# A change to a kernel

A Trainium2 kernel in raw Bass. Each change is traced through the code before it is run; then its result is given, and at the end why.

## The inputs

From the reference program:

~~~python
kernel_name = 'mk_recurrent_d1_jaxref_r8_d7aa6b'
~~~

The reference program's inputs, by name, type and shape:

~~~text
L0_attn_x: float32 [16, 512, 128]
L0_attn_conv_w: float32 [128, 1, 4]
L0_attn_conv_b: float32 [128]
L0_attn_W_r: float32 [128, 128]
L0_attn_b_r: float32 [128]
L0_attn_W_i: float32 [128, 128]
L0_attn_b_i: float32 [128]
L0_attn_log_a: float32 [128]
L0_attn_W_out: float32 [128, 128]
L0_attn_gamma: float32 [128]
L0_ffn_wqkv: float32 [2, 128, 1536]
L0_ffn_q_scale: float32 [2, 64]
L0_ffn_k_scale: float32 [2, 64]
L0_ffn_wo: float32 [2, 512, 128]
L0_ffn_ln_g: float32 [2, 128]
L0_ffn_ln_b: float32 [2, 128]
L0_ffn_w1: float32 [2, 128, 682]
L0_ffn_b1: float32 [2, 682]
L0_ffn_w2: float32 [2, 341, 128]
L0_ffn_b2: float32 [2, 128]
~~~

## The kernel

This version passes the check below.

~~~python
from contextlib import ExitStack
import numpy as np
import concourse.bass as bass
from concourse import mybir
F32 = mybir.dt.float32
BF16 = mybir.dt.bfloat16
ALU = mybir.AluOpType
ACT = mybir.ActivationFunctionType
AX = mybir.AxisListType.X
NB, L, D = 16, 512, 128
TPB = L // 128
NT = NB * TPB
DEPTH, HEADS, DH, WIN = 2, 8, 64, 64
INNER = HEADS * DH
HID = 341
CH = [(0, 128), (128, 128), (256, 85)]
LN_EPS = 1e-5
RMS_EPS = 1e-6
LN2 = 0.6931471805599453
class Queue:
    def __init__(self, sem):
        self.sem, self.items, self.count, self.seen, self.last = sem, [], 0, {}, None
    def wait(self, *toks):
        for t in toks:
            if t is not None and self.seen.get(id(t[0]), 0) < t[1]:
                self.seen[id(t[0])] = t[1]
                self.items.append(lambda e, t=t: e.wait_ge(t[0], t[1]))
    def put(self, ins):
        self.items.append(ins)
    def run(self, ins, *waits):
        self.wait(*waits)
        self.count += 1
        self.last = (self.sem, self.count)
        self.items.append(lambda e: ins(e).then_inc(self.sem, 1))
        return self.last
    def emit(self, e):
        for i in self.items:
            i(e)
class Dma:
    def __init__(self, sem):
        self.sem, self.count = sem, 0
    def start(self, q, out, in_, *waits):
        q.wait(*waits)
        self.count += 16
        q.put(lambda e: e.dma_start(out, in_).then_inc(self.sem, 16))
        return (self.sem, self.count)
def mm(out, lhsT, rhs, start=True, stop=True):
    return lambda e: e.matmul(out, lhsT, rhs, start=start, stop=stop, skip_group_check=True)
def tr(out, in_, ident):
    return lambda e: e.transpose(out, in_, ident)
def act(out, in_, f, **kw):
    return lambda e: e.activation(out, in_, f, **kw)
def tt(out, a, b, op):
    return lambda e: e.tensor_tensor(out, a, b, op)
def ts(out, a, s1, s2, op0, op1=None):
    if op1 is None:
        return lambda e: e.tensor_scalar(out, a, s1, None, op0)
    return lambda e: e.tensor_scalar(out, a, s1, s2, op0, op1)
def stt(out, a, s, b, op0, op1):
    return lambda e: e.scalar_tensor_tensor(out, a, s, b, op0, op1)
def cp(out, a):
    return lambda e: e.tensor_copy(out, a)
def zero(out, v=0.0):
    return lambda e: e.memset(out, v)
def program(nc, d, out):
    ctx = ExitStack()
    with ctx:
        def sb(name, shape, dt=F32):
            return ctx.enter_context(nc.sbuf_tensor(name, shape, dt))
        def sem(name):
            return ctx.enter_context(nc.semaphore(name))
        pe, sc, ve, po, sp = (Queue(sem(n)) for n in ("s_pe", "s_act", "s_dve", "s_pool", "s_sp"))
        X = sb("X", [128, NB * L])
        A = sb("A", [128, NB * L])
        B = sb("B", [128, NB * L])
        wqkv = sb("wqkv", [128, DEPTH, 3 * INNER])
        wo = sb("wo", [128, DEPTH, 4, 128])
        w1 = sb("w1", [128, DEPTH, 2 * HID])
        w2 = sb("w2", [128, DEPTH, 3, 128])
        wr = sb("wr", [128, 3, 128])
        tabl = sb("tabl", [128, 2, TPB, 2, DH])
        qks = sb("qks", [128, 2, DEPTH, 2, DH])
        cols = sb("cols", [128, 32])
        gam = sb("gam", [128, 128])
        idf = sb("idf", [128, 128])
        idb = sb("idb", [128, 128], BF16)
        avg = sb("avg", [128, 128])
        mask = sb("mask", [128, 2, 512], BF16)
        cst = sb("cst", [128, 8])
        ab = sb("ab", [128, 16])
        st = sb("st", [128, 4, 6])
        mv = sb("mv", [128, NT, 2])
        rst = sb("rst", [128, NT])
        ss = sb("ss", [128, 16])
        rr = sb("rr", [128, 16])
        nm = sb("nm", [128, 8])
        den = sb("den", [128, 8])
        rden = sb("rden", [128, 8])
        t1 = sb("t1", [128, 1024])
        t3 = sb("t3", [128, 1024])
        t2 = sb("t2", [128, 1024])
        P = sb("P", [128, 8, 128])
        PT = sb("PT", [128, 8, 128])
        qbd = sb("qbd", [128, 8, 128])
        kT = sb("kT", [128, 4, 64 + L])
        Vn = sb("Vn", [128, TPB, INNER])
        Vs = sb("Vs", [128, TPB, INNER])
        oT = sb("oT", [128, 4, L])
        hT = sb("hT", [128, 2, L])
        h2 = sb("h2", [128, L])
        sq = sb("sq", [128, L])
        rsd = sb("rsd", [128, L])
        ps = ctx.enter_context(nc.psum_tensor("ps", [128, 8, 512], F32))
        CB, BR, BI, LA, CW = (cols[:, i:i + 1] for i in range(5))
        cw = [cols[:, 4 + j:5 + j] for j in range(4)]
        def lcol(l, j):
            return cols[:, 8 + 9 * l + j:9 + 9 * l + j]
        one, eps_ln, eps_rms, ln2x8 = (cst[:, i:i + 1] for i in range(4))
        ld = Dma(sem("s_ld"))
        lw = Dma(sem("s_lw"))
        lt = Dma(sem("s_tab"))
        ring = [Dma(sem(f"s_x{i}")) for i in range(4)]
        xt = [t1[:, 0:512], t1[:, 512:1024], t2[:, 0:512], t2[:, 512:1024]]
        xd = d["x"].rearrange("b (t p) d -> b p t d", p=128)
        od = out.rearrange("b (t p) d -> b p t d", p=128)
        def load_x(b, *waits):
            return ring[b % 4].start(sp, xt[b % 4].rearrange("p (t d) -> p t d", t=TPB), xd[b], *waits)
        xtok = {}
        for b in range(4):
            xtok[b] = load_x(b)
        for t_, n in ((cols, "cols"), (idf, "idf"), (wr, "wr")):
            small = ld.start(sp, t_[:], d[n])
        for t_, n in ((wqkv, "wqkv"), (idb, "idb"), (mask, "mask"), (avg, "avg"), (wo, "wo"),
                      (w1, "w1"), (w2, "w2")):
            big = lw.start(sp, t_[:], d[n])
        big = lw.start(sp, gam[:], d["gamma"].partition_broadcast(128))
        for i, n in enumerate(("q_scale", "k_scale")):
            flat = d[n].rearrange("l e -> (l e)")
            big = lw.start(sp, qks[:, i, :, 0, :], d[n].partition_broadcast(128))
            big = lw.start(sp, qks[:, i, :, 1, 0:32], d[n][:, 32:64].partition_broadcast(128))
            big = lw.start(sp, qks[:, i, :, 1, 32:64], d[n][:, 0:32].partition_broadcast(128))
        for i, v in enumerate((1.0, LN_EPS, RMS_EPS, 8 * LN2)):
            ve.run(zero(cst[:, i:i + 1], v))
        ve.run(zero(qbd[:]))
        ve.run(zero(kT[:, :, 0:64]))
        ve.run(zero(Vs[0:64, 0, :]))
        ve.run(zero(hT[64:128, :, 0:1]))
        consts = ve.run(zero(h2[64:128, 0:1]))
        def barrier():
            toks = [q.last for q in (pe, sc, ve, po) if q.last]
            for q in (pe, sc, ve, po, sp):
                q.wait(*toks)
        sc.put(lambda e: e.preload_act_table_set("natural_log_exp_and_others"))
        sc.wait(consts)
        xn = [A[:, 0:512], A[:, 512:1024]]
        xn_free = {}
        for b in range(NB):
            xb = xt[b % 4].rearrange("p (t d) -> p t d", t=TPB)
            ve.wait(xtok[b])
            for t in range(TPB):
                k = ve.run(lambda e, t=t, xb=xb: e.bn_stats(st[:, t, :], xb[:, t, :]))
            ve.wait(k)
            for t in range(TPB):
                k = ve.run(lambda e, t=t, b=b: e.bn_aggr(mv[:, b * TPB + t, :], st[:, t, :]))
            r4 = rst[:, b * TPB:(b + 1) * TPB]
            k = sc.run(act(r4, mv[:, b * TPB:(b + 1) * TPB, 1], ACT.Ln, bias=eps_ln), k)
            k = sc.run(act(r4, r4, ACT.Exp, scale=-0.5), k)
            ve.wait(k, xn_free.get(b - 2))
            for t in range(TPB):
                n = b * TPB + t
                k = ve.run(ts(xn[b % 2][:, t * 128:(t + 1) * 128], xb[:, t, :], mv[:, n, 0:1], rst[:, n:n + 1],
                              ALU.subtract, ALU.mult))
            if b + 4 < NB:
                xtok[b + 4] = load_x(b + 4, k)
            pe.wait(k, small, xn_free.get(("ps", b - 2)))
            for t in range(TPB):
                k = pe.run(tr(ps[:, b % 2, t * 128:(t + 1) * 128], xn[b % 2][:, t * 128:(t + 1) * 128], idf[:]))
            xn_free[b] = k
            xn_free["ps", b] = sc.run(act(X[:, b * L:(b + 1) * L], ps[:, b % 2, :], ACT.Copy), k)
        barrier()
        ax, ez, u, dd, lnu, ru, la8 = (ab[:, i:i + 1] for i in range(7))
        nx, mx = ab[:, 7:8], ab[:, 8:9]
        k = ve.run(ts(nx, LA, -1.0, None, ALU.mult), small)
        k = ve.run(tt(ax, LA, nx, ALU.max), k)
        k = sc.run(act(ez, ax, ACT.Exp, scale=-1.0), k)
        k = ve.run(ts(u, ez, 1.0, None, ALU.add), k)
        k2 = sc.run(act(lnu, u, ACT.Ln), k)
        k = ve.run(ts(dd, u, -1.0, None, ALU.add), k)
        k = ve.run(tt(dd, ez, dd, ALU.subtract), k)
        ve.run(ts(mx, nx, 0.0, None, ALU.max))
        k = ve.run(lambda e: e.reciprocal(ru, u), k)
        k = ve.run(stt(dd, dd, ru, lnu, ALU.mult, ALU.add), k, k2)
        k = ve.run(tt(dd, dd, mx, ALU.add), k)
        la = ve.run(ts(la8, dd, -8.0, None, ALU.mult), k)
        xc = [t1[:, 0:512], t1[:, 512:1024]]
        it = [t2[:, 0:512], t2[:, 512:1024]]
        free = {}
        for b in range(NB):
            x = X[:, b * L:(b + 1) * L]
            y = xc[b % 2]
            k = ve.run(ts(y, x, cw[3], CB, ALU.mult, ALU.add), free.get(("pe", b - 2)))
            for s in (1, 2, 3):
                k = ve.run(stt(y[:, s:], x[:, :L - s], cw[3 - s], y[:, s:], ALU.mult, ALU.add), k)
            p0, p1 = 2 * (b % 2), 2 * (b % 2) + 1
            k1 = pe.run(mm(ps[:, p0, :], wr[:, 0, :], y), k, free.get(("r", b - 2)))
            k2 = pe.run(mm(ps[:, p1, :], wr[:, 1, :], y), free.get(("i", b - 2)))
            free["pe", b] = k2
            free["r", b] = sc.run(act(A[:, b * L:(b + 1) * L], ps[:, p0, :], ACT.Sigmoid, bias=BR), k1)
            k = sc.run(act(it[b % 2], ps[:, p1, :], ACT.Sigmoid, bias=BI), k2, free.get(("dv", b - 2)))
            free["i", b] = k
            free["dv", b] = ve.run(tt(B[:, b * L:(b + 1) * L], it[b % 2], y, ALU.mult), k)
        barrier()
        sc.put(lambda e: e.preload_act_table_set("natural_log_exp_and_others"))
        ea = {}
        for b in range(NB):
            a = A[:, b * L:(b + 1) * L]
            ea[b] = sc.run(act(a, a, ACT.Exp, scale=la8), la)
        w4 = [t1[:, 0:512], t1[:, 512:1024], t2[:, 0:512], t2[:, 512:1024]]
        sr, hs = {}, {}
        for b in range(NB):
            a, w = A[:, b * L:(b + 1) * L], w4[b % 4]
            k = po.run(tt(w, a, a, ALU.mult), ea[b], hs.get(("w", b - 4)))
            k = ve.run(ts(w, w, 1.0, -1.0, ALU.min, ALU.mult), k)
            k = sc.run(act(w, w, ACT.Sqrt, bias=one), k)
            bb = B[:, b * L:(b + 1) * L]
            k = ve.run(tt(bb, bb, w, ALU.mult), k)
            hs["w", b] = k
            hs[b] = ve.run(lambda e, a=a, bb=bb: e.tensor_tensor_scan(a, a, bb, 0.0, ALU.mult, ALU.add), k)
        barrier()
        sc.put(lambda e: e.preload_act_table_set("natural_log_exp_and_others"))
        free = {}
        for b in range(NB):
            a, w, bk = A[:, b * L:(b + 1) * L], w4[b % 4], b % 4
            pe.wait(hs[b], free.get(b - 4))
            for t in range(TPB):
                k = pe.run(mm(ps[:, bk, t * 128:(t + 1) * 128], a[:, t * 128:(t + 1) * 128], wr[:, 2, :]))
            k = sc.run(act(w, ps[:, bk, :], ACT.Square), k, free.get(("w", b - 4)))
            r4 = rst[:, b * TPB:(b + 1) * TPB]
            k = ve.run(lambda e, w=w, r4=r4: e.tensor_reduce(r4, w.rearrange("p (t d) -> p t d", t=TPB), AX, ALU.add), k)
            free["w", b] = k
            k = sc.run(act(r4, r4, ACT.Ln, scale=1.0 / D, bias=eps_rms), k)
            k = sc.run(act(r4, r4, ACT.Exp, scale=-0.5), k)
            ve.wait(k, big)
            for t in range(TPB):
                k = ve.run(stt(a[:, t * 128:(t + 1) * 128], ps[:, bk, t * 128:(t + 1) * 128],
                               rst[:, b * TPB + t:b * TPB + t + 1], gam[:], ALU.mult, ALU.mult))
            free[b] = k
        barrier()
        vs_lo = [Dma(sem(f"s_vl{t}")) for t in range(TPB)]
        vs_hi = [Dma(sem(f"s_vh{t}")) for t in range(TPB)]
        for l in range(DEPTH):
            sc.put(lambda e: e.preload_act_table_set("natural_log_exp_and_others"))
            tb = lt.start(sp, tabl[:], d["tab"])
            for i in range(2):
                for s in range(2):
                    k = ve.run(tt(tabl[:, i, :, s, :], tabl[:, i, :, s, :],
                                  qks[:, i, l, s, :].unsqueeze(1).to_broadcast([128, TPB, DH]), ALU.mult), big, tb)
            tabk = k
            T = {}
            tq = [t1, t3]
            def shift_in(b):
                x = X[:, b * L:(b + 1) * L]
                h = hT[:, b % 2, :]
                free = T.get(("vm", 4 * b - 5))
                ve.run(cp(h[0:64, :], x[0:64, :]), free, T.get(("x", b)))
                T["h", b] = ve.run(cp(h[64:128, 1:L], x[64:128, 0:L - 1]))
            def turn_qk(i):
                c0 = tq[i % 2][:]
                pe.wait(T["tn", i], T.get(("PT", i - 1)))
                for bank in (5, 6):
                    for c in range(4):
                        m = 4 * (bank - 5) + c
                        k = pe.run(tr(ps[:, bank, c * 128:(c + 1) * 128], c0[:, m * 128:(m + 1) * 128], idf[:]))
                    T["tp", i, bank] = k
                T["tqk", i] = k
            def keep_qk(i):
                t = i % TPB
                src = ps[:, 5, :].rearrange("p (g q) -> p g q", q=64)
                sc.run(act(qbd[0:64, :, 0:64], src[0:64], ACT.Copy), T["tp", i, 5], T.get(("sim", i - 1)))
                sc.run(act(qbd[64:128, :, 64:128], src[64:128], ACT.Copy))
                T["qk", i] = sc.run(act(kT[:, :, 64 + t * 128:64 + (t + 1) * 128],
                                        ps[:, 6, :].rearrange("p (c q) -> p c q", c=4), ACT.Copy), T["tp", i, 6])
            def qk_proj(i):
                b, t = divmod(i, TPB)
                h = hT[:, b % 2, t * 128:(t + 1) * 128]
                pe.wait(T["h", b], T.get(("t2", i - 1)), big)
                for n in range(2):
                    k = pe.run(mm(ps[:, n, :], h, wqkv[:, l, n * 512:(n + 1) * 512]))
                T["qkv", i] = k
            def square(i):
                s2 = t2[:].rearrange("p (h e) -> p h e", e=DH)
                s16 = ps[:, 0:2, :].rearrange("p i (h e) -> p (i h) e", e=DH)
                k = sc.run(act(s2, s16, ACT.Square), T["qkv", i], T.get(("add", i - 1)))
                k = ve.run(lambda e: e.tensor_reduce(ss[:], s2, AX, ALU.add), k, T.get(("rr", i - 1)))
                T["ss", i] = ve.run(ts(ss[:], ss[:], 1e-24, None, ALU.max), k)
            def rotate(i):
                t = i % TPB
                r1 = tq[i % 2]
                qk = ps[:, 0:2, :].rearrange("p i (h e) -> p i h e", e=DH)
                o1 = r1[:].rearrange("p (i h e) -> p i h e", i=2, e=DH)
                o2 = t2[:].rearrange("p (i h e) -> p i h e", i=2, e=DH)
                C = tabl[:, :, t, 0, :].unsqueeze(2).to_broadcast([128, 2, HEADS, DH])
                S = tabl[:, :, t, 1, :]
                ve.run(tt(o1, qk, C, ALU.mult), tabk, T.get(("tqk", i - 2)))
                for s in range(2):
                    k = ve.run(tt(o2[:, :, :, 32 * s:32 * s + 32], qk[:, :, :, 32 - 32 * s:64 - 32 * s],
                                  S[:, :, 32 * s:32 * s + 32].unsqueeze(2).to_broadcast([128, 2, HEADS, 32]), ALU.mult))
                T["t2", i] = k
                T["add", i] = po.run(tt(r1[:], r1[:], t2[:], ALU.add), k)
            def v_proj(i):
                b, t = divmod(i, TPB)
                h = hT[:, b % 2, t * 128:(t + 1) * 128]
                pe.wait(T["h", b], T.get(("v", i - 1)))
                T["vm", i] = pe.run(mm(ps[:, 2, :], h, wqkv[:, l, 1024:1536]))
            def keep_v(i):
                t = i % TPB
                T["v", i] = sc.run(act(Vn[:, t, :], ps[:, 2, :], ACT.Copy), T["vm", i], T.get(("av", i - 4)),
                                   T.get(("vs", i - 4)), T.get(("vslo", i - 3)))
                shift_v(i)
            def shift_v(i):
                t = i % TPB
                if t > 0:
                    T["vslo", i] = vs_lo[t].start(sp, Vs[0:64, t, :], Vn[64:128, t - 1, :], T["v", i], T.get(("av", i - 4)))
                T["vs", i] = vs_hi[t].start(sp, Vs[64:128, t, :], Vn[0:64, t, :], T["v", i], T.get(("av", i - 4)))
            def norm_rt(i):
                k = sc.run(act(rr[:], ss[:], ACT.Ln, scale=65536.0), T["ss", i], T.get(("tn", i - 1)))
                T["rr", i] = sc.run(act(rr[:], rr[:], ACT.Exp, scale=-0.5, bias=ln2x8), k)
            def scale_qk(i):
                v = tq[i % 2][:].rearrange("p (h e) -> p h e", e=DH)
                T["tn", i] = po.run(tt(v, v, rr[:].unsqueeze(2).to_broadcast([128, 16, DH]), ALU.mult),
                                    T["add", i], T["rr", i])
            def turn_p(i):
                pe.wait(T["pn", i], T.get(("qk", i + 1)))
                for g in range(8):
                    k = pe.run(tr(ps[:, 5 + g // 4, (g % 4) * 128:(g % 4 + 1) * 128], P[:, g, :], idf[:]))
                T["tp2", i] = k
            def keep_p(i):
                T["PT", i] = sc.run(act(PT[:], ps[:, 5:7, :].rearrange("p s (g q) -> p (s g) q", g=4), ACT.Copy),
                                    T["tp2", i], T.get(("av", i - 1)))
            def sims(i):
                t = i % TPB
                pe.wait(T["qk", i], T.get(("e", i - 1)))
                for s in range(2):
                    pe.put(mm(ps[:, 3 + s, :], idb[:], mask[:, min(t, 1), :], True, False))
                    for c in (2 * s, 2 * s + 1):
                        for w in range(2):
                            g = 2 * c + w
                            k0 = t * 128 + w * 64
                            k = pe.run(mm(ps[:, 3 + s, (g % 4) * 128:(g % 4 + 1) * 128], qbd[:, g, :],
                                          kT[:, c, k0:k0 + 128], False, True))
                T["sim", i] = k
            def row_max(i):
                S8 = ps[:, 3:5, :].rearrange("p s (g k) -> p (s g) k", g=4)
                T["nm", i] = ve.run(lambda e: e.tensor_reduce(nm[:], S8, AX, ALU.max, negate=True),
                                    T["sim", i], T.get(("e", i - 1)))
            def exps(i):
                sc.wait(T["nm", i], T.get(("tp2", i - 1)), T.get(("pn", i - 1)))
                for g in range(8):
                    k = sc.run(act(P[:, g, :], ps[:, 3 + g // 4, (g % 4) * 128:(g % 4 + 1) * 128], ACT.Exp,
                                   bias=nm[:, g:g + 1], accum_out=den[:, g:g + 1]))
                T["e", i] = k
            def normalise(i):
                k = ve.run(lambda e: e.reciprocal(rden[:], den[:]), T["e", i])
                T["pn", i] = ve.run(tt(P[:], P[:], rden[:].unsqueeze(2).to_broadcast([128, 8, 128]), ALU.mult), k)
            def attend(i):
                b, t = divmod(i, TPB)
                pe.wait(T["PT", i], T["v", i], T["vs", i], T.get(("vslo", i)), T.get(("o", i - 1)), T.get("misc"))
                for c in range(4):
                    for w in range(2):
                        for hh in range(2):
                            V = Vn if w else Vs
                            h = 2 * c + hh
                            k = pe.run(mm(ps[64 * hh:64 * hh + 64, 7, c * 128 + w * 64:c * 128 + w * 64 + 64],
                                          V[:, t, h * DH:(h + 1) * DH], PT[:, 2 * c + w, 64 * hh:64 * hh + 64]))
                T["av", i] = k
            def keep_o(i):
                b, t = divmod(i, TPB)
                T["o", i] = sc.run(act(oT[:, :, t * 128:(t + 1) * 128],
                                       ps[:, 7, :].rearrange("p (c q) -> p c q", c=4), ACT.Copy),
                                   T["av", i], T.get(("wo", b - 1)))
            def proj(b):
                pe.wait(T["o", 4 * b + 3])
                for c in range(4):
                    k = pe.run(mm(ps[:, 7, :], wo[:, l, c, :], oT[:, c, :], c == 0, c == 3))
                T["wo", b] = k
                x = X[:, b * L:(b + 1) * L]
                k = ve.run(tt(x, ps[:, 7, :], x, ALU.add), k)
                T["misc"] = k
                ve.run(cp(h2[0:64, :], x[0:64, :]), k, T.get(("hn", b - 1)))
                T["h2", b] = ve.run(cp(h2[64:128, 1:L], x[64:128, 0:L - 1]))
            def mean(b):
                k = pe.run(mm(ps[:, 7, :], avg[:], h2[:]), T["h2", b], T["o", min(4 * b + 4, NT - 1)])
                T["misc"] = T["hc", b] = ve.run(tt(sq[:], h2[:], ps[:, 7, :], ALU.subtract), k, T.get(("hn", b - 1)))
                T["sq", b] = sc.run(act(rsd[:], sq[:], ACT.Square), T["hc", b], T.get(("hn", b - 1)))
            def var(b):
                l9 = lcol(l, 0), lcol(l, 1)
                k = pe.run(mm(ps[:, 7, :], avg[:], rsd[:]), T["sq", b], T["o", min(4 * b + 5, NT - 1)])
                k = sc.run(act(rsd[:], ps[:, 7, :], ACT.Ln, bias=eps_ln), k)
                T["misc"] = k
                k = sc.run(act(rsd[:], rsd[:], ACT.Exp, scale=-0.5), k)
                hn = B[:, b * L:(b + 1) * L]
                k = ve.run(tt(hn, sq[:], rsd[:], ALU.mult), k)
                T["hn", b] = ve.run(ts(hn, hn, l9[0], l9[1], ALU.mult, ALU.add), k)
            shift_in(0)
            for i in range(NT + 9):
                j, n = i - 2, i - 3
                if 0 <= j < NT:
                    turn_qk(j)
                    keep_qk(j)
                if i >= 7 and (i - 7) % 4 == 0 and (i - 7) // 4 < NB:
                    proj((i - 7) // 4)
                if i >= 8 and (i - 8) % 4 == 0 and (i - 8) // 4 < NB:
                    mean((i - 8) // 4)
                if i >= 9 and (i - 9) % 4 == 0 and (i - 9) // 4 < NB:
                    var((i - 9) // 4)
                if i < NT:
                    qk_proj(i)
                    square(i)
                    norm_rt(i)
                if 0 <= j < NT:
                    sims(j)
                    row_max(j)
                if i < NT:
                    rotate(i)
                    scale_qk(i)
                if 0 <= n < NT:
                    turn_p(n)
                    keep_p(n)
                if 0 <= j < NT:
                    exps(j)
                    normalise(j)
                if i < NT:
                    v_proj(i)
                    keep_v(i)
                    if i % TPB == 2 and i // TPB + 1 < NB:
                        shift_in(i // TPB + 1)
                if 0 <= n < NT:
                    attend(n)
                    keep_o(n)
            barrier()
            gl = [t1[:, 0:512], t1[:, 512:1024], t2[:, 0:512]]
            hh = [P[:].rearrange("p g q -> p (g q)"), PT[:].rearrange("p g q -> p (g q)")]
            hx = [[hh[0][:, 0:512], hh[0][:, 512:1024], t2[:, 512:1024]],
                  [hh[1][:, 0:512], hh[1][:, 512:1024], rsd[:]]]
            U = {}
            for b in range(NB + 1):
                if b < NB:
                    hn = B[:, b * L:(b + 1) * L]
                    for j, (o, n) in enumerate(CH):
                        kg = pe.run(mm(ps[0:n, 3 + j, :], w1[:, l, HID + o:HID + o + n], hn), U.get(("g", j)))
                        ka = pe.run(mm(ps[0:n, j, :], w1[:, l, o:o + n], hn), U.get(("a", j)))
                        U["g", j] = sc.run(act(gl[j][0:n, :], ps[0:n, 3 + j, :], ACT.Gelu,
                                               bias=lcol(l, 6 + j)[0:n, :]), kg, U.get(("a", j)))
                        U["a", j] = ve.run(stt(hx[b % 2][j][0:n, :], ps[0:n, j, :], lcol(l, 3 + j)[0:n, :],
                                               gl[j][0:n, :], ALU.add, ALU.mult), ka, U["g", j], U.get(("y", b - 2)))
                        U["h", b] = U["a", j]
                if b >= 1:
                    c = b - 1
                    pe.wait(U["h", c], U.get(("x", c - 2)))
                    for j, (o, n) in enumerate(CH):
                        k = pe.run(mm(ps[:, 6 + c % 2, :], w2[0:n, l, j, :], hx[c % 2][j][0:n, :], j == 0, j == 2))
                    U["y", c] = k
                    x = X[:, c * L:(c + 1) * L]
                    U["x", c] = ve.run(stt(x, ps[:, 6 + c % 2, :], lcol(l, 2), x, ALU.add, ALU.add), k)
            barrier()
        st_out = [Dma(sem(f"s_o{i}")) for i in range(4)]
        last, fr, ot = {}, {}, {}
        for b in range(4):
            xtok[b] = load_x(b)
        gs = [P[:].rearrange("p g q -> p (g q)")[:, 0:512], P[:].rearrange("p g q -> p (g q)")[:, 512:1024],
              PT[:].rearrange("p g q -> p (g q)")[:, 0:512], PT[:].rearrange("p g q -> p (g q)")[:, 512:1024]]
        for b in range(NB):
            x, s, g, bk = X[:, b * L:(b + 1) * L], A[:, b * L:(b + 1) * L], gs[b % 4], b % 4
            pe.wait(fr.get(b - 4))
            for t in range(TPB):
                k = pe.run(tr(ps[:, bk, t * 128:(t + 1) * 128], x[:, t * 128:(t + 1) * 128], idf[:]))
            fr[b] = k = sc.run(act(g, ps[:, bk, :], ACT.Silu), k, ot.get(b - 4))
            k = ve.run(tt(g, g, s, ALU.mult), k)
            k = ve.run(tt(g, g, xt[b % 4], ALU.add), k, xtok[b])
            ot[b] = st_out[bk].start(sp, od[b], g.rearrange("p (t d) -> p t d", t=TPB), k)
            last[bk] = ot[b]
            if b + 4 < NB:
                xtok[b + 4] = load_x(b + 4, k)
        sp.wait(*last.values())
        block = ctx.enter_context(nc.Block())
        @block.tensor
        def _(e):
            pe.emit(e)
        @block.scalar
        def _(e):
            sc.emit(e)
        @block.vector
        def _(e):
            ve.emit(e)
        @block.gpsimd
        def _(e):
            po.emit(e)
        @block.sync
        def _(e):
            sp.emit(e)
def constants():
    f = np.float32
    half = np.arange(0, DH, 2, dtype=f)
    inv = (f(1.0) / np.power(f(10000.0), half / f(DH), dtype=f)).astype(f)
    t = np.arange(L, dtype=f)
    fr = (t[:, None] * inv[None, :]).astype(f)
    fr = np.concatenate([fr, fr], -1).astype(np.float64)
    base = (half + f(0.4 * DH)) / f(1.4 * DH)
    power = (t - f(L // 2)) / f(WIN // 2)
    scale = np.power(base[None, :].astype(np.float64), power[:, None].astype(np.float64))
    scale = np.concatenate([scale, scale], -1)
    cos, sin = np.cos(fr), np.sin(fr)
    sgn = np.concatenate([-np.ones(32), np.ones(32)])[None, :]
    tab = np.stack([np.stack([8 * cos * scale, 8 * sin * scale * sgn], 1),
                    np.stack([cos / scale, sin / scale * sgn], 1)], 0)
    tab = tab.reshape(2, TPB, 128, 2, DH).transpose(2, 0, 1, 3, 4).astype(f)
    q = np.arange(64)[:, None]
    k = np.arange(128)[None, :]
    ok = (k >= q) & (k <= q + 64)
    first = ok & (k >= 64)
    mask = np.zeros((2, 2, 64, 2, 2, 128), f)
    for v in range(2):
        for w in range(2):
            good = first if (v == 0 and w == 0) else ok
            mask[v, :, :, :, w, :] = np.where(good, 0.0, -1e30)[None, :, None, :]
    mask = mask.reshape(2, 128, 512).transpose(1, 0, 2)
    eye = np.eye(128, dtype=f)
    return tab, mask, eye
def kernel(**inputs):
    import ml_dtypes
    import concourse.bacc as bacc
    from concourse.bass_utils import run_bass_kernel_spmd as run
    a = {n.split("_", 2)[2]: np.ascontiguousarray(v) for n, v in inputs.items()}
    tab, mask, eye = constants()
    cols = np.zeros((128, 32), np.float32)
    cols[:, 0], cols[:, 1], cols[:, 2], cols[:, 3] = a["conv_b"], a["b_r"], a["b_i"], a["log_a"]
    cols[:, 4:8] = a["conv_w"][:, 0, :]
    w2 = np.zeros((128, DEPTH, 3, 128), np.float32)
    for l in range(DEPTH):
        c = cols[:, 8 + 9 * l:17 + 9 * l]
        c[:, 0], c[:, 1], c[:, 2] = a["ln_g"][l], a["ln_b"][l], a["b2"][l]
        for j, (o, n) in enumerate(CH):
            c[:n, 3 + j] = a["b1"][l, o:o + n]
            c[:n, 6 + j] = a["b1"][l, HID + o:HID + o + n]
            w2[:n, l, j, :] = a["w2"][l, o:o + n, :]
    feed = {
        "x": a["x"], "cols": cols, "idf": eye, "idb": eye.astype(ml_dtypes.bfloat16),
        "mask": mask.astype(ml_dtypes.bfloat16), "avg": np.full((128, 128), 1.0 / D, np.float32), "tab": tab,
        "wr": np.stack([a["W_r"].T, a["W_i"].T, a["W_out"].T], 1),
        "wqkv": a["wqkv"].transpose(1, 0, 2), "w1": a["w1"].transpose(1, 0, 2), "w2": w2,
        "wo": a["wo"].reshape(DEPTH, 4, 128, 128).transpose(2, 0, 1, 3),
        "gamma": a["gamma"], "q_scale": a["q_scale"], "k_scale": a["k_scale"],
    }
    feed = {n: np.ascontiguousarray(v) for n, v in feed.items()}
    nc = bacc.Bacc("TRN2", target_bir_lowering=False, num_devices=1)
    d = {n: nc.dram_tensor(f"in_{n}", v.shape, mybir.dt.from_np(v.dtype), kind="ExternalInput").ap() for n, v in feed.items()}
    out = nc.dram_tensor("out_0", (NB, L, D), F32, kind="ExternalOutput").ap()
    program(nc, d, out)
    r = run(nc, [{f"in_{n}": v for n, v in feed.items()}], core_ids=[0])
    return r.results[0]["out_0"]
~~~

## The check

Each version is built for the chip and then run in the instruction-level simulator with its race detector on. The run must end, and the outputs must be finite and agree with the reference within bounds. A version can fail by a data race, a semaphore race, a deadlock, NaN or inf, wrong values, a read of memory that it has not written, or a refusal by the build. The simulator fills memory that was never written with NaN and refuses most reads of bytes that still belong to an earlier tile. The race detector takes semaphore waits and drains, with what follows from them, as order. Queue order serves between TensorE's matmuls and transposes, except in the row-tile case below; on another engine it does not order a compute instruction's write after an earlier compute instruction's read, whatever the distance. It also counts as data races, when nothing orders them, two engines on one PSUM bank and 32-partition quadrant, reads included; two matmuls from different row tiles of one tiling mode into one bank and quadrant; and two Pool instructions in which different Q7 cores both read or both write the same 16 partitions, the cores being counted from each operand's start partition. A wait on an engine's compute instruction covers its earlier compute instructions. Most reads of SBUF or PSUM bytes last written under another tensor's name are refused, padding included.

## Change 1, to the kernel above

~~~diff
--- before.py
+++ after.py
@@ -258,6 +258,10 @@
             tabk = k
             T = {}
             tq = [t1, t3]
+            def vbank(i):
+                return 2 if i % 2 else 7
+            def obank(i):
+                return vbank(i + 4)
             def shift_in(b):
                 x = X[:, b * L:(b + 1) * L]
                 h = hT[:, b % 2, :]
@@ -277,9 +281,10 @@
                 t = i % TPB
                 src = ps[:, 5, :].rearrange("p (g q) -> p g q", q=64)
                 sc.run(act(qbd[0:64, :, 0:64], src[0:64], ACT.Copy), T["tp", i, 5], T.get(("sim", i - 1)))
-                sc.run(act(qbd[64:128, :, 64:128], src[64:128], ACT.Copy))
-                T["qk", i] = sc.run(act(kT[:, :, 64 + t * 128:64 + (t + 1) * 128],
-                                        ps[:, 6, :].rearrange("p (c q) -> p c q", c=4), ACT.Copy), T["tp", i, 6])
+                T["qk", i] = sc.run(act(qbd[64:128, :, 64:128], src[64:128], ACT.Copy))
+                T["kt", i] = ve.run(cp(kT[:, :, 64 + t * 128:64 + (t + 1) * 128],
+                                       ps[:, 6, :].rearrange("p (c q) -> p c q", c=4)), T["tp", i, 6],
+                                    T.get(("sim", i - 1)))
             def qk_proj(i):
                 b, t = divmod(i, TPB)
                 h = hT[:, b % 2, t * 128:(t + 1) * 128]
@@ -310,11 +315,11 @@
             def v_proj(i):
                 b, t = divmod(i, TPB)
                 h = hT[:, b % 2, t * 128:(t + 1) * 128]
-                pe.wait(T["h", b], T.get(("v", i - 1)))
-                T["vm", i] = pe.run(mm(ps[:, 2, :], h, wqkv[:, l, 1024:1536]))
+                pe.wait(T["h", b], T.get(("v", i - 1)), T.get(("o", i - 4)))
+                T["vm", i] = pe.run(mm(ps[:, vbank(i), :], h, wqkv[:, l, 1024:1536]))
             def keep_v(i):
                 t = i % TPB
-                T["v", i] = sc.run(act(Vn[:, t, :], ps[:, 2, :], ACT.Copy), T["vm", i], T.get(("av", i - 4)),
+                T["v", i] = sc.run(act(Vn[:, t, :], ps[:, vbank(i), :], ACT.Copy), T["vm", i], T.get(("av", i - 4)),
                                    T.get(("vs", i - 4)), T.get(("vslo", i - 3)))
                 shift_v(i)
             def shift_v(i):
@@ -330,7 +335,7 @@
                 T["tn", i] = po.run(tt(v, v, rr[:].unsqueeze(2).to_broadcast([128, 16, DH]), ALU.mult),
                                     T["add", i], T["rr", i])
             def turn_p(i):
-                pe.wait(T["pn", i], T.get(("qk", i + 1)))
+                pe.wait(T["pn", i], T.get(("qk", i + 1)), T.get(("kt", i + 1)))
                 for g in range(8):
                     k = pe.run(tr(ps[:, 5 + g // 4, (g % 4) * 128:(g % 4 + 1) * 128], P[:, g, :], idf[:]))
                 T["tp2", i] = k
@@ -339,7 +344,7 @@
                                     T["tp2", i], T.get(("av", i - 1)))
             def sims(i):
                 t = i % TPB
-                pe.wait(T["qk", i], T.get(("e", i - 1)))
+                pe.wait(T["qk", i], T["kt", i], T.get(("e", i - 1)))
                 for s in range(2):
                     pe.put(mm(ps[:, 3 + s, :], idb[:], mask[:, min(t, 1), :], True, False))
                     for c in (2 * s, 2 * s + 1):
@@ -364,38 +369,40 @@
                 T["pn", i] = ve.run(tt(P[:], P[:], rden[:].unsqueeze(2).to_broadcast([128, 8, 128]), ALU.mult), k)
             def attend(i):
                 b, t = divmod(i, TPB)
-                pe.wait(T["PT", i], T["v", i], T["vs", i], T.get(("vslo", i)), T.get(("o", i - 1)), T.get("misc"))
+                pe.wait(T["PT", i], T["v", i], T["vs", i], T.get(("vslo", i)), T.get(("o", i - 1)), T.get(("v", i + 2)), T.get("misc"))
                 for c in range(4):
                     for w in range(2):
                         for hh in range(2):
                             V = Vn if w else Vs
                             h = 2 * c + hh
-                            k = pe.run(mm(ps[64 * hh:64 * hh + 64, 7, c * 128 + w * 64:c * 128 + w * 64 + 64],
+                            k = pe.run(mm(ps[64 * hh:64 * hh + 64, obank(i), c * 128 + w * 64:c * 128 + w * 64 + 64],
                                           V[:, t, h * DH:(h + 1) * DH], PT[:, 2 * c + w, 64 * hh:64 * hh + 64]))
                 T["av", i] = k
             def keep_o(i):
                 b, t = divmod(i, TPB)
                 T["o", i] = sc.run(act(oT[:, :, t * 128:(t + 1) * 128],
-                                       ps[:, 7, :].rearrange("p (c q) -> p c q", c=4), ACT.Copy),
+                                       ps[:, obank(i), :].rearrange("p (c q) -> p c q", c=4), ACT.Copy),
                                    T["av", i], T.get(("wo", b - 1)))
-            def proj(b):
-                pe.wait(T["o", 4 * b + 3])
+            def proj(b, z):
+                pe.wait(T["o", 4 * b + 3], T.get(("v", min(z + 2, NT - 1))))
                 for c in range(4):
-                    k = pe.run(mm(ps[:, 7, :], wo[:, l, c, :], oT[:, c, :], c == 0, c == 3))
+                    k = pe.run(mm(ps[:, obank(z), :], wo[:, l, c, :], oT[:, c, :], c == 0, c == 3))
                 T["wo", b] = k
                 x = X[:, b * L:(b + 1) * L]
-                k = ve.run(tt(x, ps[:, 7, :], x, ALU.add), k)
+                k = ve.run(tt(x, ps[:, obank(z), :], x, ALU.add), k)
                 T["misc"] = k
                 ve.run(cp(h2[0:64, :], x[0:64, :]), k, T.get(("hn", b - 1)))
                 T["h2", b] = ve.run(cp(h2[64:128, 1:L], x[64:128, 0:L - 1]))
-            def mean(b):
-                k = pe.run(mm(ps[:, 7, :], avg[:], h2[:]), T["h2", b], T["o", min(4 * b + 4, NT - 1)])
-                T["misc"] = T["hc", b] = ve.run(tt(sq[:], h2[:], ps[:, 7, :], ALU.subtract), k, T.get(("hn", b - 1)))
+            def mean(b, z):
+                k = pe.run(mm(ps[:, obank(z), :], avg[:], h2[:]), T["h2", b], T.get(("v", min(z + 2, NT - 1))),
+                           T.get(("o", min(z - 2, NT - 1))))
+                T["misc"] = T["hc", b] = ve.run(tt(sq[:], h2[:], ps[:, obank(z), :], ALU.subtract), k, T.get(("hn", b - 1)))
                 T["sq", b] = sc.run(act(rsd[:], sq[:], ACT.Square), T["hc", b], T.get(("hn", b - 1)))
-            def var(b):
+            def var(b, z):
                 l9 = lcol(l, 0), lcol(l, 1)
-                k = pe.run(mm(ps[:, 7, :], avg[:], rsd[:]), T["sq", b], T["o", min(4 * b + 5, NT - 1)])
-                k = sc.run(act(rsd[:], ps[:, 7, :], ACT.Ln, bias=eps_ln), k)
+                k = pe.run(mm(ps[:, obank(z), :], avg[:], rsd[:]), T["sq", b], T.get(("v", min(z + 2, NT - 1))),
+                           T.get(("o", min(z - 2, NT - 1))), T["misc"])
+                k = sc.run(act(rsd[:], ps[:, obank(z), :], ACT.Ln, bias=eps_ln), k)
                 T["misc"] = k
                 k = sc.run(act(rsd[:], rsd[:], ACT.Exp, scale=-0.5), k)
                 hn = B[:, b * L:(b + 1) * L]
@@ -407,16 +414,24 @@
                 if 0 <= j < NT:
                     turn_qk(j)
                     keep_qk(j)
-                if i >= 7 and (i - 7) % 4 == 0 and (i - 7) // 4 < NB:
-                    proj((i - 7) // 4)
-                if i >= 8 and (i - 8) % 4 == 0 and (i - 8) // 4 < NB:
-                    mean((i - 8) // 4)
-                if i >= 9 and (i - 9) % 4 == 0 and (i - 9) // 4 < NB:
-                    var((i - 9) // 4)
+                if 0 <= n < NT:
+                    normalise(n)
+                if 0 <= i - 1 < NT:
+                    keep_v(i - 1)
+                if 0 <= n - 1 < NT:
+                    keep_o(n - 1)
                 if i < NT:
                     qk_proj(i)
                     square(i)
                     norm_rt(i)
+                    if i % TPB == 2 and i // TPB + 1 < NB:
+                        shift_in(i // TPB + 1)
+                if i >= 7 and (i - 7) % 4 == 0 and (i - 7) // 4 < NB:
+                    proj((i - 7) // 4, n)
+                if i >= 8 and (i - 8) % 4 == 0 and (i - 8) // 4 < NB:
+                    mean((i - 8) // 4, n)
+                if i >= 9 and (i - 9) % 4 == 0 and (i - 9) // 4 < NB:
+                    var((i - 9) // 4, n)
                 if 0 <= j < NT:
                     sims(j)
                     row_max(j)
@@ -428,15 +443,11 @@
                     keep_p(n)
                 if 0 <= j < NT:
                     exps(j)
-                    normalise(j)
                 if i < NT:
                     v_proj(i)
-                    keep_v(i)
-                    if i % TPB == 2 and i // TPB + 1 < NB:
-                        shift_in(i // TPB + 1)
                 if 0 <= n < NT:
                     attend(n)
-                    keep_o(n)
+            var(NB - 1, NT + 6)
             barrier()
             gl = [t1[:, 0:512], t1[:, 512:1024], t2[:, 0:512]]
             hh = [P[:].rearrange("p g q -> p (g q)"), PT[:].rearrange("p g q -> p (g q)")]
~~~

### Trace

1. Hunks in order.
- `vbank(i)`: 2 for odd i, 7 for even i. `obank(i) = vbank(i + 4)` has the same parity, so the same bank.
- `keep_qk`: the kT copy moves from the Scalar to the Vector engine, token `T["kt", i]`; `T["qk", i]` now covers only qbd.
- `v_proj`/`keep_v`: bank 2 becomes `vbank(i)`, with an added wait on `("o", i-4)`.
- `turn_p` and `sims` add waits on `kt`.
- `attend`/`keep_o`: bank 7 becomes `obank(i)`, with an added wait on `("v", i+2)`.
- `proj`, `mean`, `var` take z and use `obank(z)`.
- Loop: `normalise(n)`, `keep_v(i-1)`, `keep_o(n-1)` move to the next trip; `shift_in` and the proj group move; a tail `var(NB-1, NT+6)` is added.

2. Token order at build time. `keep_v(i-1)` in trip i reads `T["vm", i-1]`, set by `v_proj` in trip i-1. `keep_o(n-1)` in trip i reads `T["av", i-4]`, set in trip i-1. `normalise(n)` reads `T["e", i-3]`, set by `exps(j)` in trip i-1. `attend(n)` in trip i reads `T["v", i-3]`, set in trip i-2. No KeyError arises there.

3. Loop end. NT = 64, so i runs 0..72. `keep_o(n-1)` needs i-4 ≤ 63, so the last is trip 67. `proj(15)` falls in trip 67 and reads `T["o", 63]`, set earlier in that trip. `mean(15)` is trip 68, `var(15)` trip 69: (69-9)%4 = 0, 60//4 = 15 < 16. So `var(15)` already runs inside the loop, and the tail call `var(NB - 1, NT + 6)` is a second run of it.

4. What does the second `var(15)` compute? The first: `avg @ rsd` where rsd holds Square(sq), then rsd becomes Ln, then Exp(-0.5·), then hn = sq·rsd and scale/shift. The second call reads rsd with `mm(..., avg[:], rsd[:])`, but rsd now holds 1/std and not the squares. It forms mean over channels of 1/std (all channels equal, since avg is full), then Ln, Exp(-0.5): rsd2 = (1/std + eps)^(-0.5) = about sqrt(std). Then hn = sq·sqrt(std) instead of sq/std. B for b = 15 is overwritten with wrong finite values, unless std is 1.

5. Is that second run racing before it is wrong? PE: `k = pe.run(mm(ps[:, obank(z)...], rsd), T["sq", 15], T["v", 63], T["o", 63], T["misc"])`. z = 70, bank 7. `T["misc"]` after the first var is the Ln token; the Ln wrote rsd from PSUM. The next instruction, `Exp` in place `act(rsd[:], rsd[:], ACT.Exp, scale=-0.5)`, writes rsd later on the Scalar engine, and its token is only local k. The second matmul reads rsd waiting only on Ln. So does anything order this read after the Exp? The PE queue between trip 69 and the tail: trips 70, 71, 72 issue nothing (j = 68 and up, n = 67 and up, proj index 63//4... (70-7)%4 = 3, (71-7)%4 = 0 with 64//4 = 16, excluded; (72-8)//4 = 16 excluded). So PE reaches the second matmul with only the Ln wait.

6. The same pair on the first call: the first var's Exp on the Scalar engine writes rsd, and the second var's matmul on PE reads rsd with no wait covering Exp. That is a write on one engine and a read on another, unordered. Do later Scalar tokens in the list cover it? `T["sq", 15]`, `T["v", 63]`, `T["o", 63]` all precede the first Ln. Nothing closes it. The Exp also reads nothing in PSUM, so only the rsd bytes matter: [128, 512] F32.

7. Does the build ordering of `T["misc"]` differ from that assumption? In `var`, `T["misc"] = k` follows the Ln line and precedes the Exp line, and `T["misc"]` is read by the next `var` in its wait list. So Ln it is. The tail's PE wait is on semaphore count N for s_act; Exp is N+1.

8. Could an earlier fault be met first? PSUM banks by trip. Trip i: `v_proj(i)` writes bank p(i); `attend(i-3)` writes the other parity. v(i-1), read in trip i by `keep_v`, occupies p(i-1) = p(i-3). `attend(n)` waits on `("v", n+2)` = v(i-1), set in trip i: closed. `v_proj(i)` waits o(i-4), same parity, set in trip i by `keep_o(n-1)`: closed.

9. proj in trip i uses obank(i-3) and waits v(i-1); the previous same-bank output is o(i-5), older than the awaited `o` at 4b+3 = i-4: closed. Its Vector read is token misc, which attend(n) waits on. `mean` waits v(z+2) and o(z-2) on its bank; `var` likewise with misc. `v_proj(i+1)` uses that bank too: PE has waited misc through `attend(n)` in trip i, closed. In trips 67 to 69 n is past 63, so no attend follows, but then proj(z=64, bank 7), mean(65, bank 2) and var(66, bank 7) follow: mean needs h2, after proj's add; var waits misc. Closed.

10. kT on Vector: it overwrites columns read by sims(i-4), waits `sim(i-1)`, and sims waits kt. For bank 6, `turn_qk(j)` waits `PT(j-1)`, meaning the keep_p in the previous trip; turn_p waits kt. Closed. Vector instruction input/output in fp32 is legal.

11. P: `exps(j)` waits `pn(j-1)`, set in this trip's `normalise(n)`, and `tp2(j-1)`, set in this trip. den: normalise's reciprocal precedes pn, so exps is ordered after it. nm: `row_max(j)` waits `e(j-1)`. hT: `shift_in` for block b+1, trip 4b+2, waits `vm(4b-1)`; `keep_v` moving changes no hT read. Its qk_proj reads precede that vm on PE. Vn: `keep_v(i-1)` waits av(i-5), vs(i-5), vslo(i-4), all set. Closed.

12. Deadlock: `attend(n)` waits v(i-1), whose Scalar copy needs vm(i-1), earlier on PE; `normalise` waits e from the previous trip. No cycle seen, so the kernel reaches the tail.

13. Weighing: the tail `var` is a repeat that reads rsd while the first var's Exp writes it; PE waits for Ln only. That is certain to lack order, and is met as the simulation runs, ahead of any comparison of outputs. The values would also be wrong (step 4). The forecast is a data race on `rsd` between the Scalar Exp of the first `var(15)` and the TensorE matmul of the second, in layer 0; wrong values stand second.

Verdict before the run: it fails with a data race (chance of passing: 3 in 100).

### Result

The version failed with a data race.

~~~text
RaceCondition: Single-core race (core 0)
READ(rsd) without proper synchronization with prior op WRITE(rsd) which is Activation instruction #1234, but this READ is only synchronized with Activation instructions through #1233.
Prior Instruction I-10092 : ACT Activation wait:S[s_act]>=1233 out=[dt.float32@rsd_set:[[512, 128], [1, 512]]] in=[dt.float32@rsd_set:[[512, 128], [1, 512]], 0, -0.5, 0] func=ActivationFunctionType.Exp  update:S[s_act]++1
Current Instruction I-3884 :  PE Matmult wait:S[s_act]>=1233 out=[dt.float32@ps_set+3584:[[4096, 128], [1, 512]]] in=[dt.float32@rsd_set:[[512, 128], [1, 512]], dt.float32@avg_set:[[128, 128], [1, 128]]] start_tensor_calc=True stop_tensor_calc=True tile_size=(128, 128) tile_position=(0, 0)  update:S[s_pe]++1
~~~

## Trying a fix

Steps 3 to 7 found it: the tail call `var(NB - 1, NT + 6)` repeats `var(15)`. Its PE matmul into bank 7 reads `rsd` after waiting for `s_act` 1233, the Ln, while the Exp, Activation #1234, writes `rsd`. The repair must remove this repeat, not merely order it.

~~~diff
--- before.py
+++ after.py
@@ -448,5 +448,4 @@
                 if 0 <= n < NT:
                     attend(n)
-            var(NB - 1, NT + 6)
             barrier()
             gl = [t1[:, 0:512], t1[:, 512:1024], t2[:, 0:512]]
~~~

Trip 69 still runs `var(15)` once, so block 15 keeps its one correct normalisation and the racing read disappears in both layers. No wait, count or space is added. The count of 1234 Scalar instructions places the failure at the end of layer 0, so its earlier trips showed no race. Layer 1 repeats them after a barrier. The remaining risk is wrong values, since outputs were never compared; the moved copies and bank choices keep their data by the code. Chance of passing: 94 in 100.

The patched version passed the check.

The pass confirms that the repeated call was the fault; the check also compared the outputs this time, and the patched version was not run on a chip. The patch cures the fault: the racing read and the second rewrite of block 15 of `B` are gone, in both layers. It gives up only the duplicate call. The moved copies, banks and waits passed together, so no hunk of them is proven alone.

## Why change 1 failed

The rule is the message's: a read must be ordered, by waits or what follows from them, after another engine's prior write of the same bytes. The Trainium skill's page "Trainium Architecture — The Big Picture" likewise calls unsynced concurrent access to the same memory a real hazard.

Before the change `var` ran once per block. Its matmul waited on `T["sq", b]`, which covers the Square that it reads, and the next block's Square waited on `T["hn", b - 1]`, which follows the Exp.

A chip would be harmed: even with the order kept, the repeat would rewrite block 15 of `B` from an `rsd` that is no longer squares (not run).

The trace in hindsight. Steps 3 and 5 to 7 decided it: the repeated `var(15)`, and the Ln token that stops one short of the Exp.

Step 10 is false in "meaning the keep_p in the previous trip". In trip i, `turn_qk(j)` asks for `PT(i-3)`, which `keep_p(n)` sets later in that same trip, so `T.get` returns None. What protects the bank is `attend` in the previous trip, which waits on `T["PT", i-4]`.

The wrong values of step 4 are absent from the patched version, since the repeat is gone. Its pass settles the bank and token doubts of steps 8 to 12 for the simulator only.

To carry over. When a call is added after a software-pipelined loop, compute the loop's last trips to see whether the loop already makes that call. Then check that the token it waits on covers the last write of the buffer it reads, not an earlier instruction in the same function.
